# A change to a kernel

A Trainium2 kernel in raw Bass. Each change is traced through the code before it is run; then its result is given, and at the end why.

## The inputs

The reference program's inputs, by name, type and shape:

~~~text
x: float32 [12500, 16]
src: int32 [412500]
dst: int32 [412500]
edge_attr_8: float32 [412500, 8]
edge_weight: float32 [412500]
L0_gnn_W1: float32 [32, 16]
L0_gnn_b1: float32 [32]
L0_gnn_W2: float32 [16, 32]
L0_gnn_b2: float32 [16]
L1_gnn_node_enc_w0: float32 [16, 64]
L1_gnn_node_enc_b0: float32 [64]
L1_gnn_node_enc_w1: float32 [64, 64]
L1_gnn_node_enc_b1: float32 [64]
L1_gnn_node_enc_g: float32 [64]
L1_gnn_node_enc_beta: float32 [64]
L1_gnn_edge_enc_w0: float32 [8, 64]
L1_gnn_edge_enc_b0: float32 [64]
L1_gnn_edge_enc_w1: float32 [64, 64]
L1_gnn_edge_enc_b1: float32 [64]
L1_gnn_edge_enc_g: float32 [64]
L1_gnn_edge_enc_beta: float32 [64]
L1_gnn_edge_blk_w0: float32 [2, 192, 64]
L1_gnn_edge_blk_b0: float32 [2, 64]
L1_gnn_edge_blk_w1: float32 [2, 64, 64]
L1_gnn_edge_blk_b1: float32 [2, 64]
L1_gnn_edge_blk_g: float32 [2, 64]
L1_gnn_edge_blk_beta: float32 [2, 64]
L1_gnn_node_blk_w0: float32 [2, 128, 64]
L1_gnn_node_blk_b0: float32 [2, 64]
L1_gnn_node_blk_w1: float32 [2, 64, 64]
L1_gnn_node_blk_b1: float32 [2, 64]
L1_gnn_node_blk_g: float32 [2, 64]
L1_gnn_node_blk_beta: float32 [2, 64]
L1_gnn_dec_w0: float32 [64, 64]
L1_gnn_dec_b0: float32 [64]
L1_gnn_dec_w1: float32 [64, 16]
L1_gnn_dec_b1: float32 [16]
~~~

## The kernel

This version passes the check below. Parts that the changes do not touch are left out, as marked.

~~~python
import itertools
import concourse.bass as bass
from concourse import mybir
from contextlib import ExitStack
F32, I32, BF16, F16 = mybir.dt.float32, mybir.dt.int32, mybir.dt.bfloat16, mybir.dt.float16
ACT = mybir.ActivationFunctionType
ALU = mybir.AluOpType
AX = mybir.AxisListType
N = 12500
E = 412500
C = 98
NP = 128 * C
G = 8
NIT = 404
NT = NIT * G
NIST = 403
NB = 26
NTP = 128 * NB
NTL = NT - (NB - 1) * 128
TABW = 258
EPS = 1e-5
MAGIC = 1597463007.0
XP = 3
GL, GN = 14, 7
ROUND = 12582912.0
SLOT_TILE = [(s // 2) + 4 * (s % 2) for s in range(G)]
TILE_SLOT = [SLOT_TILE.index(t) for t in range(G)]
def in_block(nc, progs):
    with nc.Block() as block:
        for e, go in progs.items():
            {"tensor": block.tensor, "vector": block.vector, "scalar": block.scalar,
             "gpsimd": block.gpsimd, "sync": block.sync}[e](go)
class Mark:
    def __init__(self, sem):
        self.sem, self.base = sem, 0
    def __call__(self, n):
        return self.sem, self.base + n
    def passed(self, n):
        self.base += n
def bc(ap, shape):
    return ap.to_broadcast(shape)
def build(nc, a, out):
    ctx = ExitStack()
    with ctx:
        def sbuf(c, name, shape, dt=F32):
            return c.enter_context(nc.sbuf_tensor(name, shape, dt))
        def dram(name, shape, dt=F32):
            return nc.dram_tensor(name, shape, dt, kind="Internal").ap()
        def mark(name):
            return Mark(ctx.enter_context(nc.semaphore(name)))
# ... lines 51 to 69 left out
        pair = [ctx.enter_context(nc.psum_tensor(f"pair{i}", [128, 1024], F32)) for i in range(3)]
        ps = [pair[i // 2][:, 512 * (i % 2):512 * (i % 2) + 512] for i in range(6)]
        psw = ctx.enter_context(nc.psum_tensor("psw", [128, 1024], F32))
# ... lines 73 to 114 left out
        NA = sbuf(ctx, "NA", [128, C, 128])
# ... lines 116 to 118 left out
        def lasts_ahead(F):
            E = {80: 16, 64: 20, 16: 24}[F]
            return E, ahead[:, 0:E * F].rearrange("p (q f) -> p q f", f=F)
        def warm(eng):
            eng.activation(wrm[:, 1:2], wrm[:, 0:1], ACT.Silu)
        def newton(eng, y, v, t, m):
            eng.tensor_scalar(t.bitcast(I32), v.bitcast(I32), 1, None, ALU.arith_shift_right)
            eng.drain()
            eng.tensor_scalar(y.bitcast(I32), t.bitcast(I32), -1.0, MAGIC, ALU.mult, ALU.add)
            for _ in range(3):
                eng.drain()
                eng.tensor_tensor(t, y, y, ALU.mult)
                eng.drain()
                eng.scalar_tensor_tensor(out=m, in0=t, scalar=-0.5, in1=v, op0=ALU.mult, op1=ALU.mult)
                eng.drain()
                last = eng.scalar_tensor_tensor(out=y, in0=m, scalar=1.5, in1=y, op0=ALU.add, op1=ALU.mult)
            return last
        def per(ap, n):
            return bc(ap.rearrange("p (q o) -> p q o", o=1), [128, n, 128])
# ... lines 138 to 142 left out
        def tables():
            with ExitStack() as c:
# ... lines 145 to 185 left out
                HIT, CUM, BEST, ROW, TI, GI, ZERO, CN, ES, CHAIN, CAR, TAB, SOLO = range(1, 14)
                P_HIST, P_OFF, P_ROW, P_COL = range(1, 5)
                G_IOTA, G_TRI = 6, 7
# ... lines 189 to 221 left out
                def act(eng):
                    eng.dma_start(bn[:, :], a["base_n"].partition_broadcast(2)).then_inc(d_ends.sem, 16)
                    eng.dma_start(ln[:, :], a["last_n"].partition_broadcast(2)).then_inc(d_ends.sem, 16)
                    eng.dma_start(wnat, a["ew_t"].rearrange("(p q) e -> p q e", p=128)).then_inc(d_ew.sem, 16)
# ... lines 226 to 339 left out
        def weights():
            with ExitStack() as c:
# ... lines 342 to 344 left out
                DC = 7
# ... lines 346 to 364 left out
                SPLITS = [(e_b1[i], b1t[i], 64, 8) for i in range(3)] + [(n_b1[i], b1t[3 + i], 64, 8) for i in range(3)] + [
# ... lines 366 to 372 left out
                def colv(v):
                    return v.rearrange("(p o) -> p o", o=1)
                def rowv(v):
                    return v.rearrange("(o f) -> o f", o=1)
# ... lines 377 to 384 left out
                N_SP, N_ACT, N_ZERO = 6 * 3 + 2 * 8, 4 + 2 + 12 + 4 + 4 + 8 + 5 + 12 + 1, 8
# ... lines 386 to 457 left out
                def pool(eng):
                    eng.memset(blank[:, :], 0.0).then_inc(g_blank.sem, 1)
                    for n in range(C // DC):
                        k = n % 3
                        if n >= 3:
                            eng.wait_ge(*v_gd(n - 2))
                        for q in range(DC):
                            eng.indirect_dma_start(
                                out=gd[k][:, q, :], out_offset=None, in_=tab_d,
                                in_offset=bass.IndirectOffsetOnAxis(ap=tidx[:, n * DC + q:n * DC + q + 1], axis=0)).then_inc(d_gd[k].sem, 16)
                def pe(eng):
                    eng.wait_ge(*d_w(16 * N_SP))
                    eng.wait_ge(*d_wa(16 * N_ACT))
                    for s in range(2):
                        pb = ps[4 + s][0:1, 0:64]
                        eng.matmul(pb, bct[0][:, :], w0t[s][0:64, :], start=True, stop=False)
                        if s:
                            eng.matmul(pb, bct[1][:, :], w0t[s][0:64, :], start=False, stop=False)
                        eng.matmul(pb, ones[0:1, 0:1], b0t[s][:, :], start=False, stop=True).then_inc(p_bias.sem, 1)
# ... lines 477 to 495 left out
                def diagonal(eng, dst, half):
                    eng.memset(dst[:, :], 0.0)
                    eng.drain()
                    eng.tensor_copy(dst[0:64, 0:64], half[0:64, :])
                    eng.tensor_copy(dst[64:128, 64:128], half[64:128, :])
                def split(eng, n):
                    _, left, W, times = SPLITS[n]
                    for k in range(3):
                        eng.drain()
                        eng.tensor_copy(third[n][k][:, :].rearrange("o (s f) -> o s f", s=times),
                                        bc(left[:, :].rearrange("o (s f) -> o s f", s=1), [1, times, W])).then_inc(v_third.sem, 1)
                        if k < 2:
                            eng.drain()
                            eng.tensor_tensor(rest[n][k][:, :], left[:, :], third[n][k][:, 0:W], ALU.subtract)
                            left = rest[n][k]
                def row_of(eng, to, node):
                    eng.tensor_scalar(to[:, :], node, 1.0 / GL, -(GL - 1) / (2.0 * GL), ALU.mult, ALU.add)
                    eng.drain()
                    eng.tensor_scalar(to[:, :], to[:, :], ROUND, None, ALU.add)
                    eng.drain()
                    eng.tensor_scalar(to[:, :], to[:, :], -ROUND, None, ALU.add)
                    eng.drain()
# ... lines 518 to 574 left out
        def drive(eng, step, tail):
            for j in range(19):
                step(j, j // 8, j % 8)
            with eng.Fori(2, (NIST - 3) // 8) as i:
                for b in range(3, 11):
                    step(i * 8 + b, i, b)
            for j in range(NIST, NIST + tail):
                step(j, j // 8, j % 8)
        def turns(k, d):
            return (NIST - k + d - 1) // d
        def stage(j, off):
            return not isinstance(j, int) or 0 <= j - off < NIST
        def done(eng, sem, j, off):
            v = j - (off - 1)
            if not isinstance(v, int) or v > 0:
                eng.wait_ge(sem.sem, v + sem.base)
        def landed(eng, sems, n, i, b, off):
            d = len(sems)
            gen = i * (8 // d) + (b - off) // d
            if not isinstance(gen, int) or gen >= 0:
                m = sems[(b - off) % d]
                eng.wait_ge(m.sem, (gen + 1) * (16 * n) + m.base)
        def halves(eng, m, j, off, n):
            v = (j - off) * 2 + n
            if not isinstance(v, int) or v > 0:
                eng.wait_ge(m.sem, v + m.base)
        def settle(eng, sem):
            eng.sem_inc(sem, 1)
        iow8 = bc(iow[:, :].rearrange("p (o e) -> p o e", o=1), [128, G, 128])
        def onehot(eng, P, columns, j):
            return eng.tensor_tensor(P[:, :, :], bc(columns.rearrange("p (o e) -> p o e", o=1), [128, G, 128]),
                                     bc(dlT[:, bass.ds(j * G, G)].rearrange("p (s o) -> p s o", o=1), [128, G, 128]),
                                     ALU.is_equal)
        L_BW, L_Z, L_PT, L_PRE = 2, 2, 3, 4
        v_p, p_seg, a_seg, a_h, p_pre, p_x, a_sq, v_ln, v_msg = [
            mark(f"e_{n}") for n in ("vp", "pseg", "aseg", "ah", "ppre", "px", "asq", "vln", "vmsg")]
        v_pt, p_rt, a_rt, v_sum, a_zr = [mark(f"e_{n}") for n in ("vpt", "prt", "art", "vsum", "azr")]
        p_u, v_red, v_tab = [mark(f"e_{n}") for n in ("pu", "vred", "vtab")]
        s_m = [ctx.enter_context(nc.semaphore(f"e_mark{b}")) for b in range(2)]
# ... lines 614 to 616 left out
        def edge_loop(tag, FG, table, seg_d, mlp=None, attr=False, expand=False, zsrc=None, zw=None, zout=None, ew2=None, counted=None, held=None, xp=0):
            L_GA = 2 if expand else 3
            L_LN, L_SEG = (6, 8) if mlp else (5, 6)
            L_ST = L_SUM = L_SEG + 1
            AHEAD = 3 if expand else 8 - L_LN
            GA = G - xp
            near = held is not None
            FS = (64 if mlp else 0) + (FG if ew2 is not None else 0)
            FM = FS - FG if ew2 is not None else 64
            SP_ = 128 if FS == 80 else FS
            seg_rows = seg_d.rearrange("w t f -> w (t f)")
            with ExitStack() as c:
                def many(name, shape, dt=F32, n=2):
                    return [sbuf(c, f"{tag}_{name}{b}", shape, dt) for b in range(n)]
                def landings(name, n):
                    return [Mark(c.enter_context(nc.semaphore(f"{tag}_{name}{b}"))) for b in range(n)]
                columns = psw[:, 512:640] if expand else ps[4][:, 0:128]
                L_DONE = L_SUM + 1 if mlp and zout is not None and not attr else L_ST
                ix = many("ix", [128, G], I32, n=8)
                gt = many("gt", [128, G, FG], n=8)
                thin = near and not mlp
                P = many("P", [128, G, 128], BF16 if thin else F32)
                R = many("R", [128, G, FS])
                sg = many("sg", [128, G * FS])
                if mlp:
                    hT, sq = many("hT", [128, 512]), many("sq", [128, G, 64])
                    ss, vv, yy, tt, mq = [sbuf(c, f"{tag}_{n}", [128, G]) for n in ("ss", "vv", "yy", "tt", "mq")]
                    summed = zout is not None and not attr
                    DZ = 8 if summed else 4
                    s_zt = s_z[0:DZ]
                    zt = many("z", [16 if attr else 128, 512], n=DZ)
                if expand:
                    Pt, dl = many("Pt", [128, G * 128], BF16), many("dl", [128, 2 * G * 128], BF16)
                    Bw = many("Bw", [128, G, 192], BF16, n=4)
                    s_bw = landings("bw", 4)
                if held is not None:
                    Oh, dl = many("Oh", [128, GN, xp * 128], BF16), many("dl", [128, 2 * xp * 128], F16)
                    part = [sbuf(c, f"{tag}_part{k}", [128, GN, FG, GL], BF16) for k in range(3)]
# ... lines 655 to 657 left out
                    rest = sbuf(c, f"{tag}_rest", [128, G, FG])
                if zout is not None:
                    rT = many("rT", [128, 512], n=4)
                if attr:
                    zr = sbuf(c, f"{tag}_zr", [128, G, 64])
                def near_out(k, t):
                    return pair[k][:, 512 * (t // 2) + 224 * (t % 2):512 * (t // 2) + 224 * (t % 2) + 224]
                def windows(eng, which, j, b, first):
                    k = (b - L_BW) % 4
                    done(eng, p_pre, j, L_BW + 4)
                    settle(eng, s_m[0])
                    _, at = nc.values_load_multi_w_load_instructions(
                        basei[0:1, bass.ds((j - L_BW) * G + first, 4)], engines=[which], min_val=0, max_val=N * 192,
                        skip_runtime_bounds_check_because="a tile's first dst is a node's number")
                    for t in range(4):
                        eng.dma_start(Bw[k][:, first + t, :], tb_f[bass.ds(at[t], 128 * 192)].rearrange("(p f) -> p f", f=192)
                                      ).then_inc(s_bw[k].sem, 16)
                def load_z(eng, j, b):
                    k = (b - L_Z) % DZ
                    if summed:
                        done(eng, v_sum, j, L_Z + DZ)
                    else:
                        done(eng, p_pre, j, L_Z + DZ)
                    settle(eng, s_m[0])
                    src = a["attr_t"] if attr else zsrc
                    eng.dma_start(zt[k][:, :], src[bass.ds(j - L_Z, 1), :, :].rearrange("o p n -> p (o n)")).then_inc(s_z[k].sem, 16)
                def sp(eng):
                    if held is not None:
                        eng.dma_start(seg64_d[:, NT - 96:NT, :], bc(none_d.rearrange("w (o f) -> w o f", o=1), [128, 96, 64])
                                      ).then_inc(s_blank.sem, 16)
                    def step(j, i, b):
                        if stage(j, 0) and expand and b % 2 == 0:
                            h = (b // 2) % 2
                            done(eng, v_pt, j, 3)
                            settle(eng, s_m[0])
                            eng.dma_start(dl[h][:, :], dl_d[bass.ds(j * (G * 128), 2 * G * 128)].partition_broadcast(128)
                                          ).then_inc(s_dl[h].sem, 16)
                        if stage(j, 0) and held is not None and b % 2 == 0:
                            h = (b // 2) % 2
                            done(eng, v_pt, j, 3)
                            settle(eng, s_m[0])
                            eng.dma_start(dl[h][:, :].rearrange("p (o e) -> p o e", o=2),
                                          hp_d[bass.ds(j, 2), (XP - xp) * 128:].partition_broadcast(128)).then_inc(s_dl[h].sem, 16)
                        if stage(j, L_Z) and attr:
                            load_z(eng, j, b)
                        if stage(j, L_BW) and expand:
                            windows(eng, mybir.EngineType.SP, j, b, 0)
                    drive(eng, step, L_BW if expand or attr else 0)
                    if held is not None:
                        eng.wait_ge(*s_blank(16))
                def pool(eng):
                    def step(j, i, b):
                        if stage(j, L_GA):
                            k = (b - L_GA) % 8
                            done(eng, v_ix, j, L_GA)
                            if stage(j, L_GA + 1) and mlp:
                                landed(eng, s_g, GA, i, b, L_GA + 1)
                            settle(eng, s_m[1])
                            for s in range(GA):
                                eng.indirect_dma_start(out=gt[k][:, s, :], out_offset=None, in_=table[:, :],
                                                       in_offset=bass.IndirectOffsetOnAxis(ap=ix[k][:, s:s + 1], axis=0),
                                                       ).then_inc(s_g[k].sem, 16)
                    drive(eng, step, L_GA)
                    E, early = lasts_ahead(FS)
                    for k in range(2):
                        eng.wait_ge(*s_so[k](16 * (E * 128 // G // 2)))
                    for q in range(E):
                        eng.indirect_dma_start(
                            out=early[:, q, :], out_offset=None, in_=seg_d.rearrange("w t f -> (w t) f"),
                            in_offset=bass.IndirectOffsetOnAxis(ap=lidx[:, q:q + 1], axis=0)).then_inc(s_last[q // 4].sem, 16)
                def dve(eng):
                    eng.tensor_copy(columns, iow[:, :])
                    for k in range(AHEAD):
                        eng.tensor_copy(ix[k][:, :], srcT[:, k * G:k * G + G]).then_inc(v_ix.sem, 1)
                    eng.drain()
                    if counted == 0:
                        eng.tensor_tensor(NA[:, :, 64:128], bc(cnt[:, :].rearrange("p (c o) -> p c o", o=1), [128, C, 64]),
                                          bc(e_be[0][:, :].rearrange("p (o f) -> p o f", o=1), [128, C, 64]), ALU.mult)
                    elif counted is not None:
                        for k in range(C):
                            eng.scalar_tensor_tensor(out=NA[:, k, 64:128], in0=e_be[counted][:, :], scalar=cnt[:, k:k + 1],
                                                     in1=NA[:, k, 64:128], op0=ALU.mult, op1=ALU.add)
                    if held is not None:
                        table_parts(eng)
                    def chosen(j, k, k8):
                        done(eng, p_u, j, L_LN)
                        for t in range(xp):
                            last = eng.scalar_tensor_tensor(
                                out=own[:, t, :, :], in0=bc(iow[:, 0:GL].rearrange("p (f l) -> p f l", f=1), [128, FG, GL]),
                                scalar=colT[:, bass.ds((j - L_LN) * XP + XP - xp + t, 1)],
                                in1=near_out(k, t).rearrange("p (f l) -> p f l", l=GL), op0=ALU.is_equal, op1=ALU.mult)
                        last.then_inc(v_red.sem, 1)
                        eng.drain()
                        eng.reduce_sum(gt[k8][:, GA:G, :], own[:, :, :, :], axis=AX.X)
                        eng.drain()
                    def message_parts(eng, k):
                        eng.tensor_copy(Rp[k][:, :, 0, :], R[k][:, :, :])
                        eng.drain()
                        eng.tensor_tensor(rest[:, :, :], R[k][:, :, :], Rp[k][:, :, 0, :], ALU.subtract)
                        eng.drain()
                        eng.tensor_copy(Rp[k][:, :, 1, :], rest[:, :, :])
                        eng.drain()
                        return eng.tensor_tensor(Rp[k][:, :, 2, :], rest[:, :, :], Rp[k][:, :, 1, :], ALU.subtract)
                    def indices(j, b):
                        eng.tensor_copy(ix[(b + AHEAD) % 8][:, :], srcT[:, bass.ds((j + AHEAD) * G, G)]).then_inc(v_ix.sem, 1)
                    def step(j, i, b):
                        if expand and (stage(j, 0) or stage(j, L_PT)):
                            done(eng, p_pre, j, L_PT + 2)
                            if stage(j, 0):
                                indices(j, b)
                        if mlp and summed and stage(j, L_SUM):
                            k, kz = (b - L_SUM) % 4, (b - L_SUM) % DZ
                            done(eng, p_rt, j, L_SUM)
                            landed(eng, s_ro, 1, i, b, L_SUM + 4)
                            eng.scalar_tensor_tensor(out=rT[k][:, :], in0=ps[5][:, :], scalar=gct[1][:, 0:1], in1=zt[kz][:, :],
                                                     op0=ALU.mult, op1=ALU.add).then_inc(v_sum.sem, 1)
                        if stage(j, L_PT) and expand:
                            t = b - L_PT
                            h = (t // 2) % 2
                            eng.wait_ge(s_dl[h].sem, (i * 2 + t // 4 + 1) * 16 + s_dl[h].base)
                            eng.tensor_scalar(Pt[t % 2][:, :], dl[h][:, t % 2 * G * 128:(t % 2 + 1) * G * 128], iop[:, 0:1], None,
                                              ALU.is_equal).then_inc(v_pt.sem, 1)
                        if stage(j, L_PT) and held is not None:
                            t = b - L_PT
                            h = (t // 2) % 2
                            eng.wait_ge(s_dl[h].sem, (i * 2 + t // 4 + 1) * 16 + s_dl[h].base)
                            done(eng, p_u, j, L_PT + 2)
                            for g in range(GN):
                                last = eng.tensor_scalar(Oh[t % 2][:, g, :], dl[h][:, t % 2 * xp * 128:(t % 2 + 1) * xp * 128],
                                                         iog[:, g:g + 1], None, ALU.is_equal)
                            last.then_inc(v_pt.sem, 1)
                        if stage(j, L_LN):
                            k, k8 = (b - L_LN) % 2, (b - L_LN) % 8
                            if held is not None:
                                chosen(j, k, k8)
                            done(eng, p_seg, j, L_LN + 2)
                            if ew2 is not None:
                                landed(eng, s_g, GA, i, b, L_LN)
                                last = eng.tensor_tensor(R[k][:, :, FM:FS], gt[k8][:, :, :],
                                                         bc(ew2[:, bass.ds((j - L_LN) * G, G)].rearrange("p (s o) -> p s o", o=1),
                                                            [128, G, FG]), ALU.mult)
                                if thin:
                                    eng.drain()
                                    last = message_parts(eng, k)
                                last.then_inc(v_msg.sem, 1)
                        if stage(j, 0) and ew2 is not None:
                            indices(j, b)
                        if stage(j, L_LN):
                            k = (b - L_LN) % 2
                            onehot(eng, P[k], columns, j - L_LN).then_inc(v_p.sem, 1)
                            if mlp:
                                done(eng, a_sq, j, L_LN)
                                eng.reduce_sum(ss[:, :], sq[k][:, :, :], axis=AX.X)
                                eng.drain()
                                eng.tensor_scalar(vv[:, :], ss[:, :], 1.0 / 64, EPS, ALU.mult, ALU.add)
                                eng.drain()
                                newton(eng, yy[:, :], vv[:, :], tt[:, :], mq[:, :])
                                eng.drain()
                                if zout is not None:
                                    done(eng, p_rt, j, L_LN + 2)
                                eng.tensor_tensor(R[k][:, :, 0:64], ps[2 + k][:, :].rearrange("p (s f) -> p s f", s=G),
                                                  bc(yy[:, :].rearrange("p (s o) -> p s o", o=1), [128, G, 64]),
                                                  ALU.mult).then_inc(v_ln.sem, 1)
                    drive(eng, step, L_SUM if mlp and summed else L_LN)
                def table_parts(eng):
                    x = held.rearrange("p (g l) f -> p g f l", l=GL)
                    for n in range(3):
                        for g in range(GN):
                            eng.tensor_copy(part[n][:, g, :, :], x[:, g, :, :])
                        eng.drain()
                        if n < 2:
                            for g in range(GN):
                                eng.tensor_tensor(left[:, g, :, :], x[:, g, :, :], part[n][:, g, :, :], ALU.subtract)
                            eng.drain()
                            x = left[:, :, :, :]
                    eng.drain().then_inc(v_tab.sem, 1)
                def act(eng):
                    warm(eng)
                    def step(j, i, b):
                        if stage(j, L_SEG) and attr:
                            done(eng, v_ln, j, L_SEG)
                            done(eng, p_rt, j, L_SEG + 1)
                            eng.activation(zr[:, :, :], R[(b - L_SEG) % 2][:, :, 0:64], ACT.Copy).then_inc(a_zr.sem, 1)
                        if stage(j, L_LN) and mlp:
                            k = (b - L_LN) % 2
                            done(eng, p_x, j, L_LN)
                            done(eng, v_ln, j, L_LN + 2)
                            eng.activation(sq[k][:, :, :].rearrange("p s f -> p (s f)"), ps[2 + k][:, :],
                                           ACT.Square).then_inc(a_sq.sem, 1)
                        if stage(j, L_PRE) and mlp:
                            k = (b - L_PRE) % 2
                            done(eng, p_pre, j, L_PRE)
                            done(eng, p_x, j, L_PRE + 2)
                            if attr:
                                eng.activation(hT[k][:, :], ps[k][:, :], ACT.Silu, bias=e_b0[:, 0:1]).then_inc(a_h.sem, 1)
                            else:
                                eng.activation(hT[k][:, :], ps[k][:, :], ACT.Silu).then_inc(a_h.sem, 1)
                        if stage(j, L_SEG):
                            k = (b - L_SEG) % 2
                            done(eng, p_seg, j, L_SEG)
                            landed(eng, s_so, 1, i, b, L_SEG + 2)
                            eng.activation(sg[k][:, :].rearrange("p (t f) -> p t f", t=G),
                                           psw[:, 0:G * SP_].rearrange("p (t f) -> p t f", t=G)[:, :, 0:FS],
                                           ACT.Copy).then_inc(a_seg.sem, 1)
                            if attr:
                                done(eng, p_rt, j, L_SEG)
                                landed(eng, s_ro, 1, i, b, L_SEG + 4)
                                eng.activation(rT[(b - L_SEG) % 4][:, :], ps[5][:, :], ACT.Copy, scale=gct[0][:, 0:1]).then_inc(a_rt.sem, 1)
                        if stage(j, L_Z) and mlp and not attr:
                            load_z(eng, j, b)
                        if stage(j, L_BW) and expand:
                            windows(eng, mybir.EngineType.Activation, j, b, 4)
                        if stage(j, L_ST):
                            k = (b - L_ST) % 2
                            done(eng, a_seg, j, L_ST)
                            settle(eng, s_m[0])
                            eng.dma_start(seg_rows[:, bass.ds((j - L_ST) * (G * FS), G * FS)], sg[k][:, :]).then_inc(s_so[k].sem, 16)
                        if stage(j, L_DONE) and zout is not None:
                            k = (b - L_DONE) % 4
                            if summed:
                                done(eng, v_sum, j, L_DONE)
                            else:
                                done(eng, a_rt, j, L_DONE)
                            settle(eng, s_m[0])
                            eng.dma_start(zout[bass.ds(j - L_DONE, 1), :, :].rearrange("o p n -> p (o n)"), rT[k][:, :]
                                          ).then_inc(s_ro[k].sem, 16)
                    drive(eng, step, L_DONE)
                    for k in range(2):
                        eng.wait_ge(*s_so[k](16 * turns(k, 2)))
                    for k in range(4 if zout is not None else 0):
                        eng.wait_ge(*s_ro[k](16 * turns(k, 4)))
                def pe(eng):
                    if held is not None:
                        eng.wait_ge(*v_tab(1))
                    def fetch(j, b):
                        k = (b - L_PRE) % 2
                        done(eng, v_pt, j, L_PRE)
                        done(eng, v_red, j, L_PRE + 2)
                        for t in range(xp):
                            for g in range(GN):
                                for n in range(3):
                                    last = eng.matmul(near_out(k, t), Oh[k][:, g, 128 * t:128 * t + 128],
                                                      part[n][:, g, :, :].rearrange("p f l -> p (f l)"),
                                                      start=g == 0 and n == 0 and t % 2 == 0, stop=g == GN - 1 and n == 2,
                                                      skip_group_check=True)
                        last.then_inc(p_u.sem, 1)
                    def step(j, i, b):
                        if stage(j, L_PRE) and held is not None:
                            fetch(j, b)
                        if stage(j, L_LN) and mlp:
                            k = (b - L_LN) % 2
                            done(eng, a_h, j, L_LN)
                            done(eng, v_ln, j, L_LN + 2)
                            for q in range(4):
                                eng.matmul(ps[2 + k][:, 128 * q:128 * q + 128], hT[k][:, 128 * q:128 * q + 128],
                                           mlp[0][:, :], start=q == 0, stop=False, skip_group_check=True)
                            eng.matmul(ps[2 + k][:, :], ones67[32 * mlp[1]:32 * mlp[1] + 3, :], e_b1[mlp[1]], start=False, stop=True,
                                       skip_group_check=True).then_inc(p_x.sem, 1)
                        if stage(j, L_PRE) and mlp:
                            k = (b - L_PRE) % 2
                            done(eng, a_h, j, L_PRE + 2)
                            if expand:
                                landed(eng, s_g, G, i, b, L_PRE)
                                rows = gt[(b - L_PRE) % 8][:, :, :].rearrange("p s f -> p (s f)")
                                for q in range(4):
                                    eng.matmul(ps[k][:, 128 * q:128 * q + 128], rows[:, 128 * q:128 * q + 128],
                                               ident[:, :], start=q == 0, stop=False, is_transpose=True, skip_group_check=True)
                                landed(eng, s_bw, G, i, b, L_PRE)
                                done(eng, v_pt, j, L_PRE)
                                for q, n, h in itertools.product(range(4), range(3), range(2)):
                                    t = SLOT_TILE[2 * q + h]
                                    eng.matmul(ps[k][64 * h:64 * h + 64, 128 * q:128 * q + 128], Bw[(b - L_PRE) % 4][:, t, 64 * n:64 * n + 64],
                                               Pt[k][:, 128 * t:128 * t + 128], start=False, stop=False, skip_group_check=True)
                            landed(eng, s_zt, 1, i, b, L_PRE)
                            eng.matmul(ps[k][:, :], (e_w0 if attr else zw)[:, :], zt[(b - L_PRE) % DZ][:, :],
                                       start=not expand, stop=True, skip_group_check=True).then_inc(p_pre.sem, 1)
                        if stage(j, L_SEG):
                            k = (b - L_SEG) % 2
                            done(eng, v_p, j, L_SEG)
                            if mlp:
                                done(eng, v_ln, j, L_SEG)
                            if ew2 is not None:
                                done(eng, v_msg, j, L_SEG)
                            done(eng, a_seg, j, L_SEG + 1)
                            for s in range(G):
                                t = SLOT_TILE[s]
                                for n in range(3 if thin else 1):
                                    last = eng.matmul(psw[:, SP_ * t:SP_ * t + FS], P[k][:, s, :], Rp[k][:, s, n, :] if thin else R[k][:, s, :],
                                                      start=n == 0, stop=n == 2 or not thin)
                            last.then_inc(p_seg.sem, 1)
                            if zout is not None:
                                if summed:
                                    done(eng, v_sum, j, L_SEG + 1)
                                else:
                                    done(eng, a_rt, j, L_SEG + 1)
                                if attr:
                                    done(eng, a_zr, j, L_SEG)
                                flat = (zr if attr else R[k])[:, :, :].rearrange("p s f -> p (s f)")
                                for q in range(4):
                                    last = eng.matmul(ps[5][:, 128 * q:128 * q + 128], flat[:, 128 * q:128 * q + 128], ident[:, :],
                                                      start=q == 0, stop=q == 3, is_transpose=True, skip_group_check=True)
                                last.then_inc(p_rt.sem, 1)
                    drive(eng, step, L_SEG)
                progs = {"gpsimd": pool, "vector": dve, "scalar": act, "tensor": pe}
                if mlp or held is not None:
                    progs["sync"] = sp
                in_block(nc, progs)
                for m in (v_p, p_seg, a_seg):
                    m.passed(NIST)
                v_ix.passed(NIST + AHEAD)
                for m in (a_h, p_pre, p_x, a_sq, v_ln) if mlp else ():
                    m.passed(NIST)
                if expand or near:
                    v_pt.passed(NIST)
                for k in range(8):
                    s_g[k].passed(16 * GA * turns(k, 8))
                for k in range(DZ if mlp else 0):
                    s_z[k].passed(16 * turns(k, DZ))
                for k in range(2):
                    s_so[k].passed(16 * turns(k, 2))
                    if expand or near:
                        s_dl[k].passed(16 * ((NIT // 2 - k + 1) // 2))
                for k in range(4 if zout is not None else 0):
                    s_ro[k].passed(16 * turns(k, 4))
                if attr:
                    p_rt.passed(NIST)
                    a_rt.passed(NIST)
                if mlp and summed:
                    p_rt.passed(NIST)
                    v_sum.passed(NIST)
                if ew2 is not None:
                    v_msg.passed(NIST)
                if near:
                    v_tab.passed(1)
                    for m in (p_u, v_red):
                        m.passed(NIST)
        GROUPS = [(g, min(8, C - g)) for g in range(0, C, 8)]
        N_PART = 5
        LASTS = [(q, min(4, NB - q)) for q in range(0, NB, 4)]
        s_solo, s_first, s_part = [mark(f"s_{n}") for n in ("solo", "first", "part")]
        s_last = [mark(f"s_last{n}") for n in range(len(LASTS))]
        s_sum = [mark(f"s_sum{n}") for n in range(len(GROUPS))]
        p_lt, v_lt, v_scan, p_lb, v_lb = [mark(n) for n in ("p_lt", "v_lt", "v_scan", "p_lb", "v_lb")]
        class Sums:
            def __init__(self, c, tag, seg_d, FS, agg, room, runs, turned=None):
                self.FS, self.agg, self.seg_d = FS, agg, seg_d
                self.rows = seg_d.rearrange("w t f -> (w t) f")
                self.E, self.early = lasts_ahead(FS)
                self.late = sbuf(c, f"{tag}_late", [128, NB - self.E, FS])
                self.first = sbuf(c, f"{tag}_first", [128, NB, FS])
                self.LT = sbuf(c, f"{tag}_LT", [FS, NB * 128])[:, :] if turned is None else turned[0:FS, :]
                self.run = runs[0:FS, 0:NT]
                self.solo = room[0:FS, 0:NT]
            def tiles(self, q, n):
                return self.seg_d[0, q * 128:(q + n) * 128, :].rearrange("(q p) f -> p q f", p=128)
            def sp(self, eng):
                Q = NB - 1
                eng.dma_start(self.solo, solo_d.partition_broadcast(self.FS)).then_inc(s_solo.sem, 16)
                eng.dma_start(self.first[:, 0:Q, :], self.tiles(0, Q)).then_inc(s_first.sem, 16)
                eng.dma_start(self.first[0:NTL, Q, :], self.seg_d[0, Q * 128:NT, :]).then_inc(s_first.sem, 16)
                done = 0
                for n in range(1, len(LASTS), 2):
                    upto = min(LASTS[n][0] + LASTS[n][1], Q)
                    eng.wait_ge(*v_lb(n + 1))
                    eng.dma_start(self.tiles(done, upto - done), self.first[:, done:upto, :]).then_inc(s_part.sem, 16)
                    done = upto
                eng.wait_ge(*v_lb(len(LASTS)))
                eng.dma_start(self.tiles(done, Q - done), self.first[:, done:Q, :]).then_inc(s_part.sem, 16)
                eng.dma_start(self.seg_d[0, Q * 128:NT, :], self.first[0:NTL, Q, :]).then_inc(s_part.sem, 16)
            def last(self, q):
                return self.early[:, q, :] if q < self.E else self.late[:, q - self.E, :]
            def pool_last(self, eng):
                for q in range(self.E, NB):
                    eng.indirect_dma_start(
                        out=self.last(q), out_offset=None, in_=self.rows,
                        in_offset=bass.IndirectOffsetOnAxis(ap=lidx[:, q:q + 1], axis=0)).then_inc(s_last[q // 4].sem, 16)
            def pool_sums(self, eng):
                eng.wait_ge(*s_part(16 * N_PART))
                for n, (g, m) in enumerate(GROUPS):
                    for k in range(g, g + m):
                        eng.indirect_dma_start(
                            out=self.agg[:, k, :], out_offset=None, in_=self.rows,
                            in_offset=bass.IndirectOffsetOnAxis(ap=gidx[:, k:k + 1], axis=0)).then_inc(s_sum[n].sem, 16)
            def pe(self, eng):
                FS = self.FS
                for n, (g, m) in enumerate(LASTS):
                    eng.wait_ge(*s_last[n](16 * m))
                    need(eng, v_lt, n - 5)
                    for i in range(m):
                        last = eng.matmul(ps[n % 6][0:FS, 128 * i:128 * i + 128], self.last(g + i), ident[:, :],
                                          start=i == 0, stop=i == m - 1, is_transpose=True, skip_group_check=True)
                    last.then_inc(p_lt.sem, 1)
                eng.wait_ge(*v_scan(1))
                for n, (g, m) in enumerate(LASTS):
                    need(eng, v_lb, n - 5)
                    for i in range(m):
                        w = 128 if g + i < NB - 1 else NTL
                        last = eng.matmul(ps[n % 6][0:w, FS * i:FS * i + FS], self.run[:, (g + i) * 128:(g + i) * 128 + w],
                                          ident[0:FS, 0:FS], start=i == 0, stop=i == m - 1, is_transpose=True, skip_group_check=True)
                    last.then_inc(p_lb.sem, 1)
            def dve(self, eng):
                FS = self.FS
                eng.memset(self.run[:, 0:1], 0.0)
                for n, (g, m) in enumerate(LASTS):
                    eng.wait_ge(*p_lt(n + 1))
                    eng.tensor_copy(self.LT[:, g * 128:(g + m) * 128], ps[n % 6][0:FS, 0:128 * m]).then_inc(v_lt.sem, 1)
                eng.drain()
                eng.wait_ge(*s_solo(16))
                eng.tensor_tensor_scan(self.run[:, 1:NT], self.solo[:, 0:NT - 1], self.LT[:, 0:NT - 1], 0.0, ALU.mult, ALU.add
                                       ).then_inc(v_scan.sem, 1)
                eng.wait_ge(*s_first(32))
                for n, (g, m) in enumerate(LASTS):
                    eng.wait_ge(*p_lb(n + 1))
                    for i in range(m):
                        q = g + i
                        w = 128 if q < NB - 1 else NTL
                        last = eng.scalar_tensor_tensor(out=self.first[0:w, q, :], in0=ps[n % 6][0:w, FS * i:FS * i + FS],
                                                        scalar=goes[0:w, q:q + 1], in1=self.first[0:w, q, :], op0=ALU.mult, op1=ALU.add)
                    last.then_inc(v_lb.sem, 1)
            def passed(self):
                n = len(LASTS)
                for m, v in ((s_solo, 16), (s_first, 32), (s_part, 16 * N_PART), (v_scan, 1), (p_lt, n), (v_lt, n), (p_lb, n), (v_lb, n)):
                    m.passed(v)
                for m, (_, n) in zip(s_last, LASTS):
                    m.passed(16 * n)
                for m, (_, n) in zip(s_sum, GROUPS):
                    m.passed(16 * n)
        def landed_group(n):
            return s_sum[n](16 * GROUPS[n][1])
        def rounds(order, behind, go):
            for r in range(len(GROUPS) + max(behind)):
                for s in order:
                    if 0 <= r - behind[s] < len(GROUPS):
                        go(s, r - behind[s])
        def need(eng, m, n):
            if n > 0:
                eng.wait_ge(*m(n))
        def all16(ap):
            return ap[:, :, :].rearrange("p c f -> p (c f)")
        def b16(v):
            return bc(v[:, :].rearrange("p (c o) -> p c o", o=1), [128, C, 16])
        def norm16(eng, x, t1, st):
            eng.reduce_sum(st[0][:, :], x[:, :, :], axis=AX.X)
            eng.drain()
            eng.tensor_scalar(st[1][:, :], st[0][:, :], 1.0 / 16, None, ALU.mult)
            eng.drain()
            eng.tensor_tensor(x[:, :, :], x[:, :, :], b16(st[1]), ALU.subtract)
            eng.drain()
            eng.tensor_tensor(t1[:, :, :], x[:, :, :], x[:, :, :], ALU.mult)
            eng.drain()
            eng.reduce_sum(st[0][:, :], t1[:, :, :], axis=AX.X)
            eng.drain()
            eng.tensor_scalar(st[1][:, :], st[0][:, :], 1.0 / 16, EPS, ALU.mult, ALU.add)
            eng.drain()
            newton(eng, st[2][:, :], st[1][:, :], st[0][:, :], st[3][:, :])
            eng.drain()
            return eng.tensor_tensor(x[:, :, :], x[:, :, :], b16(st[2]), ALU.mult)
        edge_loop("g1", 16, xs_d, seg80_d, mlp=(e_w1[0], 0), attr=True, zout=z_d, ew2=ew, counted=0)
        def conv1():
            with ExitStack() as c:
                room = sbuf(c, "c1_room", [128, NT])
                agg = sbuf(c, "agg80", [128, C, 80])
                tx = ys
                sums = Sums(c, "ns80", seg80_d, 80, agg, room, all16(agg), all16(agg)[:, NB * 128:2 * NB * 128])
                xT = [room[0:64, 256 * k:256 * k + 256] for k in range(2)]
                hT = [room[:, 512 + 256 * k:768 + 256 * k] for k in range(2)]
                v_tx, p_xt, a_xt, p_hid, a_hid, p_y, v_y, s_ys = [
                    mark(n) for n in ("c_vtx", "c_pxt", "c_axt", "c_phid", "c_ahid", "c_py", "c_vy", "c_sys")]
                ORDER, BEHIND = (2, 3, 0, 1), (0, 0, 1, 1)
                def quarters(m):
                    return [(h, min(4, m - 4 * h)) for h in range((m + 3) // 4)]
                def sp(eng):
                    sums.sp(eng)
                    eng.wait_ge(*v_y(len(GROUPS)))
                    eng.dma_start(ys_d.rearrange("(p c) f -> p (c f)", p=128), all16(ys)).then_inc(s_ys.sem, 16)
                    eng.wait_ge(*s_ys(16))
                def pool(eng):
                    sums.pool_last(eng)
                    sums.pool_sums(eng)
                def pe(eng):
                    sums.pe(eng)
                    def go(s, n):
                        k, (g, m) = n % 2, GROUPS[n]
# ... lines 1141 to 1165 left out
                    def go(s, n):
                        k, (g, m) = n % 2, GROUPS[n]
                        w, W = min(4, m), 128 * len(quarters(m))
                        if s == 1:
                            eng.wait_ge(*p_xt(n + 1))
                            need(eng, p_hid, n - 1)
                            eng.activation(xT[k][0:16 * w, 0:W], ps[k][0:16 * w, 0:W], ACT.Copy).then_inc(a_xt.sem, 1)
                        if s == 2:
                            eng.wait_ge(*p_hid(n + 1))
                            need(eng, p_y, n - 1)
                            eng.activation(hT[k][0:32 * w, 0:W], ps[2 + k][0:32 * w, 0:W], ACT.Relu,
                                           bias=g_b1[0:32 * w, 0:1]).then_inc(a_hid.sem, 1)
# ... lines 1178 to 1200 left out
        conv1()
        edge_loop("g2", 16, ys_d, seg16_d, ew2=ew, held=ys[:, :, :], xp=XP)
        n_in, n_t, n_x, n_h, n_hid, n_mlp, n_sq, n_ss, n_rr, n_new, n_nt, n_nT, n_u, n_out, n_dec, n_fin, n_end, n_tb = [
            mark(f"n_{n}") for n in ("in", "t", "x", "h", "hid", "mlp", "sq", "ss", "rr", "new", "nt", "nT", "u", "out", "dec", "fin", "end", "tb")]
        n_ab = [mark(f"n_ab{k}") for k in range(2)]
        def node_phase(tag, seg_d, w0, b0, stage_i, edges=None, nxt=None):
            with ExitStack() as c:
                enc, dec = edges is None, nxt is None
                FS = 16 if enc else 64
                def two(name, shape):
                    return [sbuf(c, f"{tag}_{name}{b}", shape) for b in range(2)]
# ... lines 1212 to 1216 left out
                AB = two("AB", [128, 8, 128]) if not dec else None
                TB = [sbuf(c, f"{tag}_TB{b}", [128, 8, 192], BF16) for b in range(2)] if not dec else None
# ... lines 1219 to 1227 left out
                ORDER, BEHIND = (6, 2, 3, 4, 7, 5, 0, 1, 8), (0, 0, 1, 1, 2, 2, 3, 3, 3)
# ... lines 1229 to 1248 left out
                def pool(eng):
                    sums.pool_last(eng)
                    sums.pool_sums(eng)
                def pe(eng):
                    sums.pe(eng)
                    def go(s, n):
                        k, (g, m) = n % 2, GROUPS[n]
                        W = 64 * m
# ... lines 1257 to 1270 left out
                        if s == 2:
                            eng.wait_ge(*n_x(n + 1))
                            need(eng, n_hid, n)
                            if enc:
                                for i in range(m // 2):
                                    K = min(64, 16 * m)
# ... lines 1277 to 1320 left out
                def act(eng):
                    warm(eng)
                    def go(s, n):
                        k, (g, m) = n % 2, GROUPS[n]
                        W = 64 * m
# ... lines 1326 to 1358 left out
                def dve(eng):
# ... lines 1360 to 1372 left out
                        def wide(v):
                            return bc(v.rearrange("p (c o) -> p c o", o=1), [128, m, 16])
# ... lines 1375 to 1396 left out
                    def go(s, n):
                        k, (g, m) = n % 2, GROUPS[n]
                        if s == 0 and enc:
                            if n % 2 == 0:
                                convolved(n)
                        elif s == 0:
                            av, sv = agg[:, g:g + m, :], NA[:, g:g + m, 64:128]
                            eng.wait_ge(*landed_group(n))
# ... lines 1405 to 1459 left out
        cg.close()
        edge_loop("s0", 64, ta_d, seg64_d, mlp=(e_w1[1], 1), expand=True, zsrc=z_d, zw=zw[0], zout=e_d, counted=1)
        node_phase("n0", seg64_d, nb_w0[0], n_b0[1], 1, edges=1, nxt=1)
        edge_loop("s1", 64, ta_d, seg64_d, mlp=(e_w1[2], 2), expand=True, zsrc=e_d, zw=zw[1], counted=2)
        node_phase("n1", seg64_d, nb_w0[1], n_b0[2], 2, edges=2)
def kernel(**inputs):
# ... lines 1466 to 1471 left out
    def padded(x, fill):
        return _np.concatenate([x, _np.full((pad,) + x.shape[1:], fill, x.dtype)])
    def slots(x):
        x = x.reshape(NIT, 2, 4, 128).transpose(3, 0, 2, 1)
        return _np.ascontiguousarray(x.reshape(128, NT))
# ... lines 1477 to 1500 left out
    for n, x in arr.items():
        x = _np.ascontiguousarray(x)
        arrays[f"in_{n}"] = x
        args[n] = nc.dram_tensor(f"in_{n}", x.shape, _mybir.dt.from_np(x.dtype), kind="ExternalInput").ap()
    out = nc.dram_tensor("out_0", (N, 16), _mybir.dt.float32, kind="ExternalOutput").ap()
# ... lines 1506 to 1509 left out
~~~

## The check

Each version is built for the chip and then run in the instruction-level simulator with its race detector on. The run must end, and the outputs must be finite and agree with the reference within bounds. A version can fail by a data race, a semaphore race, a deadlock, NaN or inf, wrong values, a read of memory that it has not written, or a refusal by the build. The simulator fills memory that was never written with NaN and refuses most reads of bytes that still belong to an earlier tile. The race detector takes semaphore waits and drains, with what follows from them, as order. Queue order serves between TensorE's matmuls and transposes, except in the row-tile case below; on another engine it does not order a compute instruction's write after an earlier compute instruction's read, whatever the distance. It also counts as data races, when nothing orders them, two engines on one PSUM bank and 32-partition quadrant, reads included; two matmuls from different row tiles of one tiling mode into one bank and quadrant; and two Pool instructions in which different Q7 cores both read or both write the same 16 partitions, the cores being counted from each operand's start partition. A wait on an engine's compute instruction covers its earlier compute instructions. Most reads of SBUF or PSUM bytes last written under another tensor's name are refused, padding included.

## Change 1, to the kernel above

~~~diff
--- before.py
+++ after.py
@@ -915,7 +915,8 @@
                                        skip_group_check=True).then_inc(p_x.sem, 1)
                         if stage(j, L_PRE) and mlp:
                             k = (b - L_PRE) % 2
-                            done(eng, a_h, j, L_PRE + 2)
+                            if not stage(j, L_LN):
+                                done(eng, a_h, j, L_PRE + 2)
                             if expand:
                                 landed(eng, s_g, G, i, b, L_PRE)
                                 rows = gt[(b - L_PRE) % 8][:, :, :].rearrange("p s f -> p (s f)")
@@ -933,11 +934,11 @@
                                        start=not expand, stop=True, skip_group_check=True).then_inc(p_pre.sem, 1)
                         if stage(j, L_SEG):
                             k = (b - L_SEG) % 2
-                            done(eng, v_p, j, L_SEG)
-                            if mlp:
+                            if not mlp:
+                                done(eng, v_p, j, L_SEG)
+                                done(eng, v_msg, j, L_SEG)
+                            elif not stage(j, L_LN):
                                 done(eng, v_ln, j, L_SEG)
-                            if ew2 is not None:
-                                done(eng, v_msg, j, L_SEG)
                             done(eng, a_seg, j, L_SEG + 1)
                             for s in range(G):
                                 t = SLOT_TILE[s]
~~~

### Trace

1. Hunks, in order, both in `pe.step` of `edge_loop`.
   - Hunk A: `done(eng, a_h, j, L_PRE + 2)` ahead of the writes to `ps[k]` (banks of `pair[0]`) becomes conditional on `not stage(j, L_LN)`. Semaphore `a_h`.
   - Hunk B: ahead of the segment matmuls (reads `P[k]`, `R[k]`, writes `psw`), `v_p` and `v_msg` are waited only when `not mlp`. `v_ln` is waited for mlp only when `not stage(j, L_LN)`. No buffer, shape or index changes.

2. Values. `done` waits for `j - off + 1`. With mlp, `L_LN, L_SEG = (6, 8)`, and `L_PRE` is 4. The removed wait asks `a_h >= j - 5`. The block above it, `if stage(j, L_LN) and mlp`, issues `done(eng, a_h, j, L_LN)`, again `a_h >= j - 5`, and its condition matches the new guard because hunk A sits under `and mlp`. The two waits are equal, with the retained one earlier on the same sequencer.

3. Does any trip lose the `a_h` wait? At j=4 and 5, `stage(j, 6)` is false, the wait stays, and its value is -1 or 0, so nothing is emitted. At j=6 the L_LN block waits for 1: tile 0's Silu has read `ps[0]` before tile 2 overwrites it. In the `Fori` body (i 2..49, b 3..10, j 19..402) `stage` is true for a non-int j, and the L_LN block emits its symbolic wait. In the tail, L_PRE runs for j up to 406, where j-6 = 400 is still inside 403. Every trip retains the order.

4. Could the TensorE reorder window undo this? The Trainium skill's TensorE page limits the window to pulling LDWEIGHTS ahead, while matmuls stay in program order. The `a_h` wait protects PSUM writes, which only matmuls make. The data-side waits for `s_g`, `s_bw`, `v_pt` and `s_zt` keep their places. Hunk A leaves the `ps[k]` ordering intact.

5. `v_ln` in hunk B: the dropped wait is `v_ln >= j - 7`. The L_LN block issues `done(eng, v_ln, j, L_LN + 2)`, offset 8, also `j - 7`. At j=8 it asks for 1, at j=200 for 193, at j=408 for 401. For j=409 and 410, `stage(j, 6)` is false (403, 404), so the `elif` waits for 402 and 403. The final two segments are covered by this retained branch.

6. Is `P[k]` written before it is read, with no `v_p` wait? In `dve.step`, for each tile in the L_LN stage, the order is `onehot(eng, P[k], ...)` with `v_p`, then `reduce_sum`, `drain`, `newton`, another `drain`, and `tensor_tensor(R[k][:, :, 0:64] ...)` with `v_ln`. `v_ln` reaching j-7 means tile j-8's layer norm finished, and its onehot came before several drains in that trip. The stated rule is that a wait on an engine's compute instruction covers its earlier compute instructions. `P[(b-8)%2]` is therefore complete.

7. Same question for the g1 message, `R[k][:, :, 64:80]`. Its write and `last.then_inc(v_msg.sem, 1)` precede the onehot in the trip of the same tile, so they also precede that tile's `v_ln`. The drains cover them as well. In s0 and s1, `ew2` is None, so no message wait existed.

8. Reverse direction: can DVE overwrite `P[k]` or `R[k]` early? Tile j-6 is written at step j behind `done(eng, p_seg, j, L_LN + 2)`, so tile j-8's matmuls are finished. `R` is also guarded by `p_rt` where `zout` is set. ACT's and DVE's waits are untouched.

9. The g2 loop: mlp is None and `ew2=ew`, so the new first branch issues both `v_p` and `v_msg`. The old code issued the same pair. `L_SEG` is 6 there, with values `j - 5`. The L_LN guard is not consulted in this branch.

10. Semaphore bases: in g1 nobody waits on `v_p` or `v_msg`, yet both are incremented 403 times and `passed(NIST)` advances both bases by 403. All increments come from DVE, in order. The last `v_ln` wait (403, at j=410) covers the last of both. The g2 wait for 403 + 1 can be met only by g2's own first increment. No new wait exists, so no cycle can be added.

11. Weighing: hunk A and the `v_ln` part of B remove exact duplicates. Dropping `v_p` and `v_msg` under mlp is the riskiest point, namely the g1 segment matmul reading `P[k]` and `R[k][:, :, 64:80]`. It is closed by `done(eng, v_ln, j, L_LN + 2)` in the loop and the `elif` wait at j=409 and 410. No left-out line bears on this. The forecast is a pass.

Verdict before the run: it passes the check (chance of passing: 96 in 100).

### Result

The version passed the check. It also gave the right result on a Trainium2 chip.

## Why change 1 passed

A near version failed with a data race:

~~~text
RaceCondition: Single-core race (core 0)
READ(g1_R1) without proper synchronization with prior op WRITE(g1_R1) which is DVE instruction #7108, but this READ is only synchronized with DVE instructions through #7107.
Prior Instruction I-2957 : DVE TensorTensor wait:S[e_g1]>=6528 out=[dt.float32@g1_R1_set+64:[[640, 128], [80, 8], [1, 16]]] in=[dt.float32@g1_gt1_set:[[128, 128], [1, 128]], dt.float32@ew_set+3208:[[3232, 128], [1, 8], [0, 16]]] op=AluOpType.mult  update:S[e_vmsg]++1
[cut]
~~~

From that version to this one:

~~~diff
--- before.py
+++ after.py
@@ -938,4 +938,6 @@
                                 done(eng, v_p, j, L_SEG)
                                 done(eng, v_msg, j, L_SEG)
+                            elif not stage(j, L_LN):
+                                done(eng, v_ln, j, L_SEG)
                             done(eng, a_seg, j, L_SEG + 1)
                             for s in range(G):
~~~

In the mlp loops the segment matmuls read `P[k]` and `R[k]` of tile j-8 without waiting on `v_p` or `v_msg`. DVE's own order covers both. For each tile it issues the message product (in g1), then `onehot`, then drains and `newton`, and last the product that increments `v_ln`. The check's rule is that a wait on an engine's compute instruction covers its earlier compute instructions.

While `stage(j, L_LN)` holds, `done(eng, v_ln, j, L_LN + 2)` earlier in the same PE step asks for j-7, exactly what `L_SEG` = 8 needs. That block stops after j=408, where it asks for 401. PE still runs j=409 and 410, for tiles 401 and 402. The weakest place is therefore the tail, and `elif not stage(j, L_LN): done(eng, v_ln, j, L_SEG)` asks there for 402 and 403.

The near version lacks that branch. Its message names the message product of tile 401: offset 3208 = 401·8, `g1_R1` from 401 mod 2, and `>=6528` = 16·8·51. The read was synchronized with DVE only through #7107, which fits a last wait of 401 covering tile 400. The reader is likely tile 401's segment matmul at j=409, since the message does not name it.

Hunk A drops a wait for `a_h` at j-5 that `done(eng, a_h, j, L_LN)` already makes.

The trace in hindsight. The forecast was right. Steps 5 to 7 decided it: step 5 found that the L_LN block ends at 401 and that j=409 and 410 need 402 and 403, and steps 6 and 7 showed that `v_ln` covers the onehot and the message. The near version's race on tile 401 confirms the tail reading, and the pass settles for the simulator that the `v_p` and `v_msg` waits were redundant under mlp. The separate chip run gave the right result. The recounted values j-5, j-7, the body range 19 to 402 and the 403 increments all agree with the code.

To carry over. When a wait in a software-pipelined loop is dropped because an earlier stage of the same step makes it, compare the two values and then run the tail trips where the earlier stage has stopped but the later one still runs. For waits on other semaphores of that engine, check that its remaining awaited compute instruction comes after theirs.
